# A change to a kernel

A Trainium2 kernel in Tile for eight cores. Each change is traced through the code before it is run; then its result is given, and at the end why.

## The inputs

From the reference program:

~~~python
kernel_name = 'mk_adaln_d1_jaxref_r2_8aa7f7'
_drawn_inputs = setup_float32
def setup_float32(seed: int=0):
    np.random.seed(seed)
    _w = jnp.asarray
    def _L0_attn_setup():
        import jax, jax.numpy as jnp
        import numpy as np
        B, S, E, H = (2, 1024, 1024, 16)
        D = E // H
        key = jax.random.key(0)
        ks = jax.random.split(key, 5)
        scale = 0.02
        return {'x': jax.random.normal(ks[0], (B, S, E), dtype=jnp.float32), 'Wq': jax.random.normal(ks[1], (E, E), dtype=jnp.float32) * scale, 'Wk': jax.random.normal(ks[2], (E, E), dtype=jnp.float32) * scale, 'Wv': jax.random.normal(ks[3], (E, E), dtype=jnp.float32) * scale, 'Wo': jax.random.normal(ks[4], (E, E), dtype=jnp.float32) * scale, 'bo': jnp.zeros((E,), dtype=jnp.float32)}
    _L0_attn_in = _L0_attn_setup()
    def _L0_ffn_setup():
        import jax, jax.numpy as jnp
        import numpy as np
        K = 2
        SCALING = 16.0 / 16.0
        key = jax.random.key(0)
        ks = jax.random.split(key, 7)
        B, T, D, O, E, R = (2, 2048, 1024, 1024, 8, 16)
        return {'x': jax.random.normal(ks[0], (B, T, D), dtype=jnp.float32), 'W': jax.random.normal(ks[1], (O, D), dtype=jnp.float32) * (1.0 / np.sqrt(D)), 'b': jax.random.normal(ks[2], (O,), dtype=jnp.float32) * 0.02, 'lora_A': jax.random.normal(ks[3], (E, R, D), dtype=jnp.float32) * (1.0 / np.sqrt(D)), 'lora_B': jax.random.normal(ks[4], (E, O, R), dtype=jnp.float32) * 0.02, 'gate_w': jax.random.normal(ks[5], (E, D), dtype=jnp.float32) * 0.02, 'gate_b': jax.random.normal(ks[6], (E,), dtype=jnp.float32) * 0.02}
    _L0_ffn_in = _L0_ffn_setup()
    _L0_c = _w((lambda *s: np.random.randn(*s).astype(np.float32) * 0.05)(4, 1024))
    _L0_wmod = _w((lambda *s: np.random.randn(*s).astype(np.float32) * 0.05)(1024, 6 * 1024) * 1024 ** (-0.5))
    _d = {'L0_attn_x': _L0_attn_in['x'], 'L0_attn_Wq': _L0_attn_in['Wq'], 'L0_attn_Wk': _L0_attn_in['Wk'], 'L0_attn_Wv': _L0_attn_in['Wv'], 'L0_attn_Wo': _L0_attn_in['Wo'], 'L0_attn_bo': _L0_attn_in['bo'], 'L0_ffn_W': _L0_ffn_in['W'], 'L0_ffn_b': _L0_ffn_in['b'], 'L0_ffn_lora_A': _L0_ffn_in['lora_A'], 'L0_ffn_lora_B': _L0_ffn_in['lora_B'], 'L0_ffn_gate_w': _L0_ffn_in['gate_w'], 'L0_ffn_gate_b': _L0_ffn_in['gate_b'], 'L0_c': _L0_c, 'L0_wmod': _L0_wmod}
    _x0 = _d['L0_attn_x']
    _d['L0_attn_x'] = jax.random.normal(jax.random.fold_in(jax.random.key(0), 1), (4, 1024, 1024), dtype=_x0.dtype)
    del _x0
    return _d
def setup_float32(seed=0):
    import zlib
    import numpy as np
    out = dict(_drawn_inputs(seed))
    spreads = {'L0_attn_bo': (0.0, 1.046)}
    factors = {'L0_attn_Wq': 8.0,
     'L0_attn_Wk': 8.0,
     'L0_attn_Wv': 5.798,
     'L0_attn_Wo': 5.807,
     'L0_ffn_b': 37.982,
     'L0_ffn_lora_A': 4.06,
     'L0_ffn_lora_B': 4.047,
     'L0_ffn_gate_w': 4.643,
     'L0_ffn_gate_b': 43.445}
    for name, (base, spread) in spreads.items():
        noise = np.random.default_rng([zlib.crc32(name.encode()), seed]).standard_normal(out[name].shape)
        drawn = base * np.exp(spread * noise) if base else spread * noise
        out[name] = jnp.asarray(drawn.astype(out[name].dtype))
    for name, factor in factors.items():
        out[name] = (out[name] * factor).astype(out[name].dtype)
    return out
def setup_inputs():
    return {k: jnp.asarray(v).astype(jnp.bfloat16) for k, v in setup_float32(0).items()}
~~~

## The kernel

This version passes the check below. Parts that the changes do not touch are left out, as marked.

~~~python
import concourse.bass as bass
import concourse.tile as tile
from concourse import mybir
from concourse.libnrt import (
    PhysicalAddress,
    TRN2_NUM_CORES_PER_NODE,
    get_dma_mask_from_physical,
    logical_to_physical_core_id,
)
from concourse.kernels.custom_comms.operand import DstId, remote_transfer
BF = mybir.dt.bfloat16
HF = mybir.dt.float16
F32 = mybir.dt.float32
ALU = mybir.AluOpType
ACTF = mybir.ActivationFunctionType
AX = mybir.AxisListType
ENG = mybir.EngineType
GROUPS = [list(range(8))]
BATCH = ("core_a", "core_b")
def input_shard_spec():
    return {
        "L0_attn_x": (BATCH, None, None),
        "L0_attn_Wq": ("hbm", None),
        "L0_attn_Wk": ("hbm", None),
        "L0_attn_Wv": ("hbm", None),
    }
def _arm_addr(arm, rank):
    lg = arm.logical % TRN2_NUM_CORES_PER_NODE
    return logical_to_physical_core_id(
        lg - lg % 8 + rank, arm.node_id_4 & 1, trn_type="TRN2"
    )
def p2p(tc, tcc, plan, idle=None):
    for arm in tc.SwitchCoreId([ENG.Pool], n=2 * TRN2_NUM_CORES_PER_NODE):
        lg = arm.logical % TRN2_NUM_CORES_PER_NODE
        rank = lg % 8
        me = logical_to_physical_core_id(lg, arm.node_id_4 & 1, trn_type="TRN2")
        taken, transfers = 0, []
        for dst, src_ap, dst_ap, sem, n in plan(rank):
            pd = _arm_addr(arm, dst)
            free = get_dma_mask_from_physical(me, pd) & ~taken
            eng = [e for e in range(16) if free >> e & 1][:n]
            assert len(eng) == n
            mask = sum(1 << e for e in eng)
            taken |= mask
            pa = PhysicalAddress.from_phys(pd)
            transfers.append(
                remote_transfer(
                    dst_ids=[DstId(rid=pa.rid, pnc=pa.pnc)],
                    dma_engine_mask=mask,
                    remote_sem=sem.sem,
                    src=src_ap,
                    dst=dst_ap,
                )
            )
        if transfers:
            tcc.remote_dma_fused(transfers)
        else:
            tcc.wait_entry_barrier(synchronizes=[idle])
def kernel(tc, ins, outs):
    nc = tc.nc
    x = ins["L0_attn_x"]
    Wq, Wk, Wv, Wo = (ins["L0_attn_" + n] for n in ("Wq", "Wk", "Wv", "Wo"))
    bo, W, bf = ins["L0_attn_bo"], ins["L0_ffn_W"], ins["L0_ffn_b"]
# ... lines 64 to 67 left out
    V, S, G, T = nc.vector, nc.scalar, nc.gpsimd, nc.tensor
# ... lines 69 to 71 left out
    def open_pool(p):
        o = p.__enter__()
        stack.append(p)
        return o
    def close_pool(n=1):
        for _ in range(n):
            stack.pop().__exit__(None, None, None)
    P = open_pool(tc.sbuf_pool(name="P", bufs=1))
    S.preload_act_table_set("natural_log_exp_and_others")
    eps_t = P.tile([128, 1], F32, name="eps_t")
    V.memset(eps_t[:], 1e-5)
    one_t = P.tile([128, 1], F32, name="one_t")
    V.memset(one_t[:], 1.0)
    Q = open_pool(tc.sbuf_pool(name="Q", bufs=1))
    H = open_pool(tc.sbuf_pool(name="H", bufs=1))
    A = open_pool(tc.sbuf_pool(name="A", bufs=1))
    psM = open_pool(tc.psum_pool(name="psM", bufs=4))
    psX = open_pool(tc.psum_pool(name="psX", bufs=4))
    def ps_m(shape, dt, name):
        return psM.tile(shape, dt, name=name, tag="mm")
    xall = Q.tile([128, 8, 1024], BF, name="xall", offset=0)
    xh = Q.tile([128, 8, 1024], HF, name="xh", offset=16384)
    c_sb = P.tile([32, 128], BF, name="c_sb")
# ... lines 95 to 97 left out
    for j in range(2):
        wm1.append(P.tile([128, 4, 256], BF, name="wm1", tag="nat", bufs=8))
# ... lines 100 to 103 left out
    def nat(src, name, shape=(128, 1024), pool=None):
        t = (pool or P).tile(list(shape), BF, name=name, tag="nat", bufs=8)
        dmas.append(nc.sync.dma_start(out=t[:], in_=src))
        return t
    for i in range(8):
        nc.sync.dma_start(out=xall[:, i, :], in_=x[0, i * 128 : (i + 1) * 128, :])
    wqk, wm2 = {}, []
    def load_weights():
        first = len(dmas)
# ... lines 113 to 119 left out
        for d in dmas[first:]:
            tc.add_manual_dep(
# ... lines 122 to 125 left out
    ident = P.tile([128, 128], BF, name="ident")
    identf = P.tile([128, 128], F32, name="identf")
# ... lines 128 to 133 left out
    identh = P.tile([128, 128], HF, name="identh")
    G.tensor_copy(out=identh[:], in_=identf[:])
    cmask = P.tile([128, 128], F32, name="cmask")
# ... lines 137 to 141 left out
    cmaskT = P.tile([128, 128], F32, name="cmaskT")
# ... lines 143 to 147 left out
    iota8 = P.tile([128, 8], F32, name="iota8")
    for i in range(8):
        G.memset(iota8[:, i : i + 1], float(i))
    sc_e = P.tile([32, 128], F32, name="sc_e")
    sc_b = P.tile([32, 3, 128], BF, name="sc_b")
    scT = P.tile([128, 8, 3, 4], BF, name="scT")
    def silu():
        S.activation(sc_e[:], c_sb[:], ACTF.Exp, scale=-1.0)
        V.tensor_scalar_add(sc_e[:], sc_e[:], 1.0)
        V.reciprocal(sc_e[:], sc_e[:])
        G.tensor_tensor(out=sc_e[:], in0=sc_e[:], in1=c_sb[:], op=ALU.mult)
        for w in range(3):
            G.tensor_copy(out=sc_b[:, w, :], in_=sc_e[:])
            if w < 2:
                G.tensor_tensor(out=sc_e[:], in0=sc_e[:], in1=sc_b[:, w, :], op=ALU.subtract)
        scT_ps = ps_m([128, 3, 32], BF, "scT_ps")
        for w in range(3):
            T.transpose(scT_ps[:, w, :], sc_b[:, w, :], ident[0:32, 0:32])
        S.copy(out=scT[:], in_=scT_ps[:].rearrange("p w (b k) -> p k w b", b=4))
    modR1 = P.tile([128, 8, 2], F32, name="modR1")
    modR2 = P.tile([128, 8, 4], F32, name="modR2")
    def modulation(wm, nt, modR, name, psum):
# ... lines 170 to 178 left out
        ms = P.tile([128, nt, 4], F32, name=name + "_s")
        V.tensor_copy(out=ms[:], in_=pm[:, :, 2, :])
        V.tensor_tensor(out=ms[:], in0=pm[:, :, 1, :], in1=ms[:], op=ALU.add)
        mo = P.tile([128, 8, nt], F32, name=name + "_o")
# ... lines 183 to 193 left out
    WqT = H.tile([128, 8, 512], BF, name="WqT")
    WkT = H.tile([128, 8, 512], BF, name="WkT")
    WvT = H.tile([128, 8, 512], BF, name="WvT")
    hT = H.tile([128, 8, 1024], HF, name="hT")
    def transpose_rows(src, dst, o, psum, eng):
        pt = psum([128, 8, 128], BF, "pt")
        for kt in range(8):
            T.transpose(pt[:, kt, :], src[:, kt * 128 : (kt + 1) * 128], ident[:])
        if eng is S:
            S.copy(out=dst[:, :, o * 128 : (o + 1) * 128], in_=pt[:])
        else:
            eng.tensor_copy(out=dst[:, :, o * 128 : (o + 1) * 128], in_=pt[:])
    def rsqrt(o, var):
        S.activation(o, var, ACTF.Ln, bias=eps_t[:, 0:1])
        S.activation(o, o, ACTF.Exp, scale=-0.5)
    def ln_stats(xt, pool):
        st = pool.tile([128, 2, 6], F32, name="st", tag="st", bufs=3)
        for u in range(2):
            V.bn_stats(out=st[:, u, :], in_=xt[:, u * 512 : (u + 1) * 512])
        mv = pool.tile([128, 2], F32, name="mv", tag="mv", bufs=3)
        V.bn_aggr(out=mv[:], in_=st[:])
        rs = pool.tile([128, 1], F32, name="rs", tag="rs", bufs=3)
        rsqrt(rs[:], mv[:, 1:2])
        return mv, rs
    def ln_apply(xt, xn, mv, rs, pool, eng):
        if eng is S:
            nb = pool.tile([128, 1], F32, name="nb", tag="nb", bufs=3)
# ... lines 221 to 230 left out
    sc_a = P.tile([128, 8], F32, name="sc_a")
    def transpose_x(hf, who):
        for e2 in range(4):
            pt = psX.tile([128, 2, 4, 128], HF, name="ptx", tag="x")
            for u in range(2):
                et = e2 * 2 + u
                for i in range(4):
                    T.transpose(
                        pt[:, u, i, :], xh[:, hf * 4 + i, et * 128 : (et + 1) * 128], identh[:]
                    )
            for u in range(2):
                et = e2 * 2 + u
                o_ap = hT[:, et, hf * 512 : (hf + 1) * 512]
                i_ap = pt[:, u, :, :].rearrange("p i t -> p (i t)")
                if who[e2] == "V":
                    V.tensor_scalar(
                        out=o_ap, in0=i_ap, scalar1=sc_a[:, et : et + 1],
                        scalar2=mod1[:, et : et + 1], op0=ALU.mult, op1=ALU.add,
                    )
                else:
                    S.activation(
                        o_ap, i_ap, ACTF.Identity, bias=mod1[:, et : et + 1],
                        scale=sc_a[:, et : et + 1],
                    )
    rs8 = P.tile([128, 8], F32, name="rs8")
    mv8 = P.tile([128, 8, 2], F32, name="mv8")
    def stats_v(i):
        st = P.tile([128, 2, 6], F32, name="st", tag="st", bufs=8)
        for u in range(2):
            V.bn_stats(out=st[:, u, :], in_=xall[:, i, u * 512 : (u + 1) * 512])
        V.bn_aggr(out=mv8[:, i, :], in_=st[:])
    def stats_s(i):
        sm = P.tile([128, 2], F32, name="sm", tag="sm", bufs=4)
        S.activation(xh[:, i, :], xall[:, i, :], ACTF.Identity, scale=1.0 / 1024, accum_out=mv8[:, i, 0:1])
        S.mul(out=sm[:, 0:1], in_=mv8[:, i, 0:1], mul=-1.0)
        S.activation(xh[:, i, :], xall[:, i, :], ACTF.Square, bias=sm[:, 0:1], accum_out=sm[:, 1:2])
        S.mul(out=mv8[:, i, 1:2], in_=sm[:, 1:2], mul=1.0 / 1024)
    def rstd(hf):
        sl = slice(hf * 4, hf * 4 + 4)
        rsqrt(rs8[:, sl], mv8[:, sl, 1])
    nb8 = P.tile([128, 8], F32, name="nb8")
    def apply_g(i):
        G.tensor_scalar(
            out=nb8[:, i : i + 1], in0=mv8[:, i, 0:1], scalar1=rs8[:, i : i + 1], scalar2=-1.0,
            op0=ALU.mult, op1=ALU.mult,
        )
        G.tensor_scalar(
            out=xh[:, i, :], in0=xall[:, i, :], scalar1=rs8[:, i : i + 1], scalar2=nb8[:, i : i + 1],
            op0=ALU.mult, op1=ALU.add,
        )
    def apply_v(i):
        V.tensor_scalar(
            out=xh[:, i, :], in0=xall[:, i, :], scalar1=mv8[:, i, 0:1], scalar2=rs8[:, i : i + 1],
            op0=ALU.subtract, op1=ALU.mult,
        )
    sc_f = P.tile([128, 8], F32, name="sc_f")
    gates = {}
    def mod_late():
        mod2 = modulation(lambda kt: wm2[kt // 2][:, kt % 2, :], 4, modR2, "mod2", ps_m)
        gates["m"] = mod2
    def mod_late_vecs():
        mod2 = gates["m"]
        G.tensor_scalar_add(sc_f[:], mod2[:, 16:24], 1.0)
        for c, name in ((0, "g_a"), (3, "g_f")):
            m = mod2[:, c * 8 : (c + 1) * 8]
            g = P.tile([128, 8], F32, name=name)
            s = P.tile([128, 8], F32, name=name + "s")
            G.tensor_scalar(out=s[:], in0=m, scalar1=0.0, scalar2=2.0, op0=ALU.is_ge, op1=ALU.mult)
            G.tensor_scalar_add(s[:], s[:], -1.0)
            G.tensor_tensor(out=g[:], in0=s[:], in1=m, op=ALU.mult)
            G.tensor_scalar_max(g[:], g[:], 0.25)
            G.tensor_tensor(out=g[:], in0=g[:], in1=s[:], op=ALU.mult)
            gates[name] = g
    Vt = A.tile([128, 8, 8, 65], HF, name="Vt")
    mx = A.tile([128, 4, 2, 8], F32, name="mx")
    ctxT = P.tile([128, 4, 1024], HF, name="ctxT")
    ctxall = P.tile([128, 8, 512], HF, name="ctxall")
    qk2 = {}
    ka_t = [A.tile([65, 2, 1024], HF, name=f"ka{i}") for i in range(3)]
    qa_t = [A.tile([65, 2, 1024], HF, name=f"qa{i}") for i in range(3)]
    units = []
    def place(lst, a, b):
        tot = float(sum(c for c, _ in lst))
        acc = 0.0
        for c, f in lst:
            units.append((a + (b - a) * acc / tot, len(units), f))
            acc += c
    def proj_qk(hp):
        res = []
        for n in range(2):
            for nm, WT_, aug in (("q", WqT, qa_t), ("k", WkT, ka_t)):
                st = {}
                def first(nm=nm, WT_=WT_, n=n, st=st):
                    if n == 0:
                        qk2[nm, hp] = A.tile([128, 1024], HF, name=nm + "p", tag=nm + "p", bufs=2)
                    st["ps"] = ps_m([128, 512], F32, "mm")
                    mms(nm, WT_, n, st, 0)
                def mms(nm, WT_, n, st, k0):
                    for kt in range(k0, k0 + 4):
                        T.matmul(
                            st["ps"][:], lhsT=WT_[:, kt, hp * 128 : (hp + 1) * 128],
                            rhs=hT[:, kt, n * 512 : (n + 1) * 512],
                            start=(kt == 0), stop=(kt == 7),
                        )
                def second(nm=nm, WT_=WT_, n=n, st=st, aug=aug):
                    mms(nm, WT_, n, st, 4)
                    t = qk2[nm, hp]
                    sl = t[:, n * 512 : (n + 1) * 512]
                    if nm == "q":
                        S.mul(out=sl, in_=st["ps"][:], mul=0.125)
                    else:
                        S.copy(out=sl, in_=st["ps"][:])
                    if n == 1:
                        for u in range(2):
                            nc.sync.dma_start(
                                out=aug[hp % 3][0:64, u, :], in_=t[u * 64 : (u + 1) * 64, :]
                            )
                res += [(2048, first), (2048, second)]
        return res
    def proj_v():
        res = []
        for i in range(8):
            st = {}
            def mms(k0, i, st):
                for kt in range(k0, k0 + 4):
                    T.matmul(
                        st["ps"][:], lhsT=hT[:, kt, i * 128 : (i + 1) * 128],
                        rhs=WvT[:, kt, :], start=(kt == 0), stop=(kt == 7),
                    )
            def first(i=i, st=st):
                st["ps"] = ps_m([128, 512], F32, "mm")
                mms(0, i, st)
            def second(i=i, st=st):
                mms(4, i, st)
                S.copy(out=Vt[:, i, :, 0:64], in_=st["ps"][:].rearrange("p (h d) -> p h d", h=8))
            res += [(2048, first), (2048, second)]
        return res
    def pass1(hp):
        def unit(rows):
            q, k = qk2["q", hp], qk2["k", hp]
            ps = psA.tile([128, 2, 1024], F32, name="p1", tag="p1")
            c0, spans = 0, []
            for i in rows:
                n = 128 * (i + 1)
                d = 0
                while d < n:
                    w = min(n - d, 512 - (c0 + d) % 512)
                    for u in range(2):
                        T.matmul(
                            ps[:, u, c0 + d : c0 + d + w],
                            lhsT=q[u * 64 : (u + 1) * 64, i * 128 : (i + 1) * 128],
                            rhs=k[u * 64 : (u + 1) * 64, d : d + w], start=True, stop=True,
                        )
                    d += w
                spans.append((i, c0, c0 + n))
                c0 += n
            for i, a, b in spans:
                dg = ps[:, :, b - 128 : b]
                V.tensor_tensor(
                    out=dg, in0=dg, in1=cmask[:].unsqueeze(1).broadcast_to([128, 2, 128]), op=ALU.add
                )
            for i, a, b in spans:
                V.tensor_reduce(out=mx[:, hp, :, i], in_=ps[:, :, a:b], axis=AX.X, op=ALU.max)
        return [
            (128 * sum(i + 1 for i in rows), lambda rows=rows: unit(rows))
            for rows in ((7,), (6, 0), (5, 1), (4, 2), (3,))
        ] + [(1, lambda: neg_max(hp))]
    nmbs = {}
    def neg_max(hp):
        nmbs[hp] = A.tile([128, 16], HF, name="nmb", tag="nmb", bufs=2)
        V.tensor_scalar_mul(nmbs[hp][:], mx[:, hp].rearrange("p u i -> p (u i)"), -1.0 / 64)
    def max_rows(hp):
        nmb = nmbs[hp]
        pm = ps_m([16, 128], HF, "pm")
        T.transpose(pm[:], nmb[:], identh[:])
        mr = A.tile([16, 128], HF, name="mr", tag="mr", bufs=2)
        V.tensor_copy(out=mr[:], in_=pm[:])
        for u in range(2):
            nc.sync.dma_start(
                out=qa_t[hp % 3][64:65, u, :].rearrange("o (i t) -> o i t", i=8),
                in_=mr[u * 8 : (u + 1) * 8, :],
            )
    OFF = [1024]
    for j in range(8):
        OFF.append(OFF[-1] + 1024 - 128 * (j + 1))
    PTs, ctxs = {}, {}
    def scores(h):
        hp, u = h // 2, h % 2
        qa, ka = qa_t[hp % 3], ka_t[hp % 3]
        dms = {}
        def diag(j4):
            if j4 == 0:
                PTs[h] = A.tile([128, OFF[8]], BF, name="PT", tag="PT", bufs=2)
            ps = ps_m([128, 512], F32, "p2")
            for jj in range(4):
                sl = slice((j4 * 4 + jj) * 128, (j4 * 4 + jj + 1) * 128)
                T.matmul(
                    ps[:, jj * 128 : (jj + 1) * 128], lhsT=ka[:, u, sl], rhs=qa[:, u, sl],
                    start=True, stop=True,
                )
            dm = dms[j4] = A.tile([128, 4, 128], F32, name="dm", tag="dm", bufs=2)
            dv = dm[:].rearrange("p j t -> p (j t)")
            S.copy(out=dv, in_=ps[:])
            G.tensor_tensor(
                out=dm[:], in0=dm[:], in1=cmaskT[:].unsqueeze(1).broadcast_to([128, 4, 128]), op=ALU.add,
            )
        def diag_exp(j4):
            S.activation(
                PTs[h][:, j4 * 512 : (j4 + 1) * 512], dms[j4][:].rearrange("p j t -> p (j t)"), ACTF.Exp
            )
        def off(b):
            ps = ps_m([128, 512], F32, "p2")
            lo = 1024 + b * 512
            for j in range(8):
                s, e = max(lo, OFF[j]), min(lo + 512, OFF[j + 1])
                if s < e:
                    q0 = 128 * (j + 1) + s - OFF[j]
                    T.matmul(
                        ps[:, s - lo : e - lo], lhsT=ka[:, u, j * 128 : (j + 1) * 128],
                        rhs=qa[:, u, q0 : q0 + e - s], start=True, stop=True,
                    )
            S.activation(PTs[h][:, lo : lo + 512], ps[:], ACTF.Exp)
        offs = [(512, lambda b=b: off(b)) for b in range(7)]
        dg = [(512, lambda: diag(0)), (512, lambda: diag(1))]
        ex = [(1, lambda: diag_exp(0)), (1, lambda: diag_exp(1))]
        return dg[:1] + offs[:2] + dg[1:] + offs[2:4] + ex[:1] + offs[4:] + ex[1:]
    def values(h):
        hp, u = h // 2, h % 2
        def half_(hf):
            if u == 0 and hf == 0:
                ctxs[hp] = A.tile([128, 8, 128], HF, name="ctx", tag="ctx", bufs=2)
            PT, ctx = PTs[h], ctxs[hp]
            av = ps_m([128, 4, 65], F32, "av")
            for ii in range(4):
                i = hf * 4 + ii
                for j in range(i + 1):
                    o0 = OFF[j] + (i - j - 1) * 128 if j < i else j * 128
                    T.matmul(
                        av[:, ii, :], lhsT=PT[:, o0 : o0 + 128], rhs=Vt[:, j, h, :],
                        start=(j == 0), stop=(j == i),
                    )
            rc = A.tile([128, 4], F32, name="rc", tag="rc", bufs=3)
            V.reciprocal(rc[:], av[:, :, 64])
            V.tensor_tensor(
                out=ctx[:, hf * 4 : hf * 4 + 4, u * 64 : (u + 1) * 64],
                in0=av[:, :, 0:64], in1=rc[:].unsqueeze(2).broadcast_to([128, 4, 64]),
                op=ALU.mult,
            )
        return [(650, lambda: half_(0)), (1690, lambda: half_(1))]
    cx = {}
    def open_ctx():
        cx["cm"] = tc.collective(replica_groups=GROUPS, shared_outs=[ctxall[:]], sems=4, stream="ctx")
        cx["cc"] = cx["cm"].__enter__()
    def send_ctx(hp):
        pt = ps_m([128, 8, 128], HF, "ptc")
        for i in range(8):
            T.transpose(pt[:, i, :], ctxs[hp][:, i, :], identh[:])
        V.tensor_copy(out=ctxT[:, hp, :], in_=pt[:].rearrange("p i t -> p (i t)"))
        def plan(rank):
            g = rank % 2
            return [
                (rank - g + d, ctxT[:, hp, d * 512 : (d + 1) * 512], ctxall[:, 4 * g + hp, :], cx["cc"].sems[hp], 8)
                for d in range(2)
            ]
        p2p(tc, cx["cc"], plan)
        cx["cc"].wait_inc(cx["cc"].sems[hp], 16, acquire=[ctxall[:, hp, :], ctxall[:, 4 + hp, :]])
    def big_weight(src, dst, g):
        def one(o):
            t = nat(src[o * 128 : (o + 1) * 128, :], "wb")
            G.tensor_scalar(
                out=t[:], in0=t[:], scalar1=gates[g][:, o : o + 1], scalar2=1.0, op0=ALU.mult, op1=ALU.mult
            )
            transpose_rows(t, late[dst], o, ps_m, S if src is Wo else V)
        return [(1024, lambda o=o: one(o)) for o in range(8)]
    late = {}
    def ones():
        G.memset(Vt[:, :, :, 64:65], 1.0)
        for t in ka_t:
            G.memset(t[64:65, :, :], 64.0)
    def open_late():
        late["WoT"] = Q.tile([128, 8, 1024], BF, name="WoT", offset=0)
        late["WT"] = Q.tile([128, 8, 1024], BF, name="WT", offset=16384)
    AT = P.tile([128, 8, 136], BF, name="AT")
    lBT = P.tile([128, 1024], BF, name="lBT")
    gbb = P.tile([128, 2, 1024], F32, name="gbb")
    bcf = P.tile([128, 2, 8], F32, name="bcf")
    bch = P.tile([128, 2, 2, 8], BF, name="bch")
    gbc = P.tile([128, 8], F32, name="gbc")
    x1 = P.tile([128, 4, 1024], F32, name="x1")
    def bias_rows(u):
        brow = P.tile([8, 128], BF, name="brow", tag="brow", bufs=2)
        nc.sync.dma_start(out=brow[:], in_=(bo, bf)[u][:].rearrange("(k p) -> k p", p=128))
        pb = ps_m([128, 8], BF, "pb")
        T.transpose(pb[:], brow[:], ident[0:8, 0:8])
        V.tensor_tensor(out=bcf[:, u, :], in0=pb[:], in1=(gates["g_a"], gates["g_f"])[u][:], op=ALU.mult)
        V.tensor_copy(out=bch[:, u, 0, :], in_=bcf[:, u, :])
        V.tensor_tensor(out=bch[:, u, 1, :], in0=bcf[:, u, :], in1=bch[:, u, 0, :], op=ALU.subtract)
        for hf in range(2):
            pr = ps_m([128, 512], F32, "pr")
            for k4 in range(4):
                kt = hf * 4 + k4
                for w in range(2):
                    T.matmul(
                        pr[:, k4 * 128 : (k4 + 1) * 128],
                        lhsT=bch[:, u, w, kt : kt + 1].broadcast_to([128, 128]),
                        rhs=ident[:], start=(w == 0), stop=(w == 1),
                    )
            S.copy(out=gbb[:, u, hf * 512 : (hf + 1) * 512], in_=pr[:])
    def x1_prep(t):
        xr = nat(x[0, bass.ds(half * 512 + t * 128, 128), :], "xr")
        G.tensor_tensor(out=x1[:, t, :], in0=xr[:], in1=gbb[:, 0, :], op=ALU.add)
    def lora_prep():
        la = nat(lA[:, :, :].rearrange("e r d -> (e r) d"), "la")
        gwt = P.tile([8, 1024], BF, name="gwt", tag="nat", bufs=8)
        nc.sync.dma_start(out=gwt[:], in_=gw[:, :])
        transpose_rows(la, AT, 0, ps_m, V)
        pg = ps_m([128, 8, 8], BF, "pg")
        for kt in range(8):
            T.transpose(pg[:, kt, :], gwt[:, kt * 128 : (kt + 1) * 128], ident[0:8, 0:8])
        V.tensor_copy(out=AT[:, :, 128:136], in_=pg[:])
    def lora_prep_b():
        lbn = P.tile([128, 8, 8, 16], BF, name="lbn", tag="nat", bufs=8)
# ... lines 553 to 556 left out
        for ot in range(8):
            G.tensor_scalar(
                out=lbn[:, ot, :, :], in0=lbn[:, ot, :, :], scalar1=gates["g_f"][:, ot : ot + 1], scalar2=1.0,
                op0=ALU.mult, op1=ALU.mult,
            )
        pl = ps_m([128, 8, 128], BF, "pl")
        for ot in range(8):
            T.transpose(pl[:, ot, :], lbn[:, ot, :, :].rearrange("p e r -> p (e r)"), ident[:])
        V.tensor_copy(out=lBT[:], in_=pl[:].rearrange("p o t -> p (o t)"))
        gbr = P.tile([128, 8], BF, name="gbr")
        nc.sync.dma_start(out=gbr[:], in_=gb_[:].unsqueeze(0).broadcast_to([128, 8]))
        V.tensor_copy(out=gbc[:], in_=gbr[:])
    def w_late(kind, o):
        if kind == "v":
            t = nat(Wv[o * 128 : (o + 1) * 128, :], "wv")
            transpose_rows(t, WvT, o, ps_m, V)
        else:
            if (kind, o) in wqk:
                t = wqk[kind, o]
            else:
                t = nat((Wq if kind == "q" else Wk)[o * 128 : (o + 1) * 128, :], "wqk")
            transpose_rows(t, WqT if kind == "q" else WkT, o, ps_m, V)
    def one(f, at, *a):
        place([(1, lambda: f(*a))], at, at)
    one(w_late, 3, "q", 1)
    one(w_late, 5, "k", 1)
    one(mod_late, 7)
    place(proj_qk(1), 9.5, 19)
    place(pass1(0), 10, 28)
    one(max_rows, 33.5, 0)
    for o in range(4):
        one(w_late, 11 + 2 * o, "v", o)
    one(mod_late_vecs, 17)
    one(ones, 17.5)
    one(open_ctx, 18)
    one(open_late, 18)
    place(proj_v(), 19.5, 41)
    place(big_weight(Wo, "WoT", "g_a"), 21, 39)
    one(w_late, 37, "q", 2)
    one(w_late, 38.5, "k", 2)
    place(pass1(1), 30, 46)
    one(max_rows, 51.5, 1)
    place(proj_qk(2), 41, 50)
    one(w_late, 44, "q", 3)
    one(w_late, 47, "k", 3)
    place(pass1(2), 50, 65)
    one(max_rows, 70, 2)
    place(proj_qk(3), 52, 66)
    place(pass1(3), 67, 82)
    one(max_rows, 87, 3)
    one(bias_rows, 26, 0)
    one(bias_rows, 28, 1)
    for t in range(4):
        one(x1_prep, 30 + 2 * t, t)
    place(big_weight(W, "WT", "g_f"), 86, 113)
    one(lora_prep, 76)
    one(lora_prep_b, 86)
    for h in range(8):
        a = 40 + 8.6 * h
        place(scores(h), a, a + 8.3)
        place(values(h), a + 10.5, a + 13)
        if h % 2:
            one(send_ctx, a + 15, h // 2)
    head = proj_qk(0)
    with tc.manual_schedule(engines={ENG.PE, ENG.DVE, ENG.Activation, ENG.Pool}):
        silu()
        for i in range(4):
            stats_v(i)
        mod1 = modulation(lambda kt: wm1[kt // 4][:, kt % 4, :], 2, modR1, "mod1", ps_m)
        load_weights()
        rstd(0)
# ... lines 628 to 637 left out
        transpose_x(0, "SVSS")
        transpose_rows(wqk["q", 0], WqT, 0, ps_m, V)
        transpose_rows(wqk["k", 0], WkT, 0, ps_m, V)
        apply_v(4)
        apply_v(5)
        apply_g(6)
        apply_v(7)
        for _, f in head[:4]:
            f()
        transpose_x(1, "SVSV")
    close_pool()
    psA = open_pool(tc.psum_pool(name="psA", bufs=1, reuse_waits="tile"))
    units.sort(key=lambda z: (z[0], z[1]))
    with tc.manual_schedule(engines={ENG.PE, ENG.DVE, ENG.Activation, ENG.Pool}):
        for _, f in head[4:]:
            f()
        for _, _, f in units:
            f()
    cx["cm"].__exit__(None, None, None)
    close_pool(3)
    close_pool()
    F = open_pool(tc.sbuf_pool(name="F", bufs=1, reuse_waits="tile"))
    psZ = open_pool(tc.psum_pool(name="psZ", bufs=8, reuse_waits="tile"))
    def ps_z(shape, dt, name):
        return psZ.tile(shape, dt, name=name, tag="z")
    recvb = F.tile([128, 4, 8, 1024], BF, name="recvb")
    PIECES = [(0, 0, 1024), (1, 0, 1024), (2, 0, 1024), (3, 0, 512), (3, 512, 768), (3, 768, 1024)]
    ccx = tc.collective(replica_groups=GROUPS, shared_outs=[recvb[:]], sems=len(PIECES), stream="out")
    cc = ccx.__enter__()
    NINC = 3 * 16 + 4 * 8
    ybs = {}
    def send_y(p, yb):
        t, lo, hi = PIECES[p]
        def plan(rank):
            if rank == 0:
                return []
            return [(0, yb[:, lo:hi], recvb[:, t, rank, lo:hi], cc.sems[p], 16 if rank < 4 else 8)]
        p2p(tc, cc, plan, recvb[:, t, 0, lo:hi])
    def arrivals(p):
        t, lo, hi = PIECES[p]
        for arm in tc.SwitchCoreId([ENG.Pool, ENG.SP], n=2 * TRN2_NUM_CORES_PER_NODE):
            if arm.logical % 8 == 0:
                o = out[:, :, lo:hi].rearrange("b (g t p) e -> t p (b g) e", g=2, t=4)[t]
                nc.sync.dma_start(out=o[:, 0, :], in_=ybs[t][:, lo:hi])
                cc.wait_inc(cc.sems[p], NINC, acquire=[recvb[:, t, 1:8, lo:hi]])
                nc.sync.dma_start(out=o[:, 1:8, :], in_=recvb[:, t, 1:8, lo:hi])
    po = {}
    def out_a(t, kts, first, last):
        for hf in range(2):
            if first:
                po[t, hf] = ps_z([128, 512], F32, "po")
            ps = po[t, hf]
            ks = [g * 4 + hp for hp in kts for g in range(2)]
            for n, kt in enumerate(ks):
                T.matmul(
                    ps[:], lhsT=ctxall[:, kt, t * 128 : (t + 1) * 128],
                    rhs=late["WoT"][:, kt, hf * 512 : (hf + 1) * 512],
                    start=(first and n == 0), stop=(last and n == len(ks) - 1),
                )
            if last:
                sl = x1[:, t, hf * 512 : (hf + 1) * 512]
                V.tensor_tensor(out=sl, in0=ps[:], in1=sl, op=ALU.add)
    def ffn_ln(t):
        xn = F.tile([128, 1024], HF, name="xn", tag="xn", bufs=3)
        mv, rs = ln_stats(x1[:, t, :], F)
        ln_apply(x1[:, t, :], xn[:], mv, rs, F, V)
        G.tensor_tensor(out=x1[:, t, :], in0=x1[:, t, :], in1=gbb[:, 1, :], op=ALU.add)
        return xn
    def ffn_t(xn):
        h2 = F.tile([128, 8, 128], HF, name="h2", tag="h2", bufs=3)
        for u in range(2):
            pt = ps_z([128, 4, 128], HF, "pth")
            for k4 in range(4):
                kt = u * 4 + k4
                T.transpose(pt[:, k4, :], xn[:, kt * 128 : (kt + 1) * 128], identh[:])
            for k4 in range(4):
                kt = u * 4 + k4
                if u:
                    V.tensor_scalar(
                        out=h2[:, kt, :], in0=pt[:, k4, :], scalar1=sc_f[:, kt : kt + 1],
                        scalar2=gates["m"][:, 8 + kt : 9 + kt], op0=ALU.mult, op1=ALU.add,
                    )
                else:
                    S.activation(
                        h2[:, kt, :], pt[:, k4, :], ACTF.Identity, bias=gates["m"][:, 8 + kt : 9 + kt],
                        scale=sc_f[:, kt : kt + 1],
                    )
        return h2
    def ffn_pa(t, h2):
        pa = ps_z([128, 136], F32, "pa")
        for kt in range(8):
            T.matmul(pa[:], lhsT=h2[:, kt, :], rhs=AT[:, kt, :], start=(kt == 0), stop=(kt == 7))
        return pa
    def ffn_g(pa):
        lg = F.tile([128, 8], F32, name="lg", tag="lg", bufs=2)
        V.tensor_tensor(out=lg[:], in0=pa[:, 128:136], in1=gbc[:], op=ALU.add)
        m8 = F.tile([128, 8], F32, name="m8", tag="m8", bufs=2)
        V.max(out=m8[:], in_=lg[:])
        ix = F.tile([128, 8], mybir.dt.uint32, name="ix", tag="ix", bufs=2)
        V.max_index(out=ix[:], in_max=m8[:], in_values=lg[:])
        ixf = F.tile([128, 2], F32, name="ixf", tag="ixf", bufs=2)
        V.tensor_copy(out=ixf[:], in_=ix[:, 0:2])
        ge = F.tile([128, 4], F32, name="ge", tag="ge", bufs=2)
        S.activation(ge[:, 2:3], m8[:, 0:1], ACTF.Exp, scale=-1.0, bias=m8[:, 1:2])
        S.activation(ge[:, 3:4], ge[:, 2:3], ACTF.Ln, bias=one_t[:, 0:1])
        S.activation(ge[:, 0:1], ge[:, 3:4], ACTF.Exp, scale=-1.0)
        S.activation(ge[:, 1:2], ge[:, 0:1], ACTF.Identity, scale=-1.0, bias=one_t[:, 0:1])
        gt = F.tile([128, 2, 8], F32, name="gt", tag="gt", bufs=2)
        for u in range(2):
            V.tensor_scalar(
                out=gt[:, u, :], in0=iota8[:], scalar1=ixf[:, u : u + 1], scalar2=ge[:, u : u + 1],
                op0=ALU.is_equal, op1=ALU.mult,
            )
        V.tensor_tensor(out=gt[:, 0, :], in0=gt[:, 0, :], in1=gt[:, 1, :], op=ALU.add)
        xa = F.tile([128, 8, 16], HF, name="xa", tag="xa", bufs=2)
        V.tensor_tensor(
            out=xa[:], in0=pa[:, 0:128].rearrange("p (e r) -> p e r", e=8),
            in1=gt[:, 0, :].unsqueeze(2).broadcast_to([128, 8, 16]), op=ALU.mult,
        )
        return xa
    def ffn_x(xa):
        pxa = ps_z([128, 128], HF, "pxa")
        T.transpose(pxa[:], xa[:].rearrange("p e r -> p (e r)"), identh[:])
        xaT = F.tile([128, 128], HF, name="xaT", tag="xaT", bufs=2)
        V.tensor_copy(out=xaT[:], in_=pxa[:])
        return xaT
    def ffn_b(t, h2, hf):
        ps = ps_z([128, 512], F32, "py")
        for kt in range(8):
            T.matmul(
                ps[:], lhsT=h2[:, kt, :], rhs=late["WT"][:, kt, hf * 512 : (hf + 1) * 512],
                start=(kt == 0), stop=False,
            )
        return ps
    def ffn_c(t, pss, xaT, hfs):
        if hfs[0] == 0:
            ybs[t] = F.tile([128, 1024], BF, name="yb", tag="yb", bufs=4)
        yb = ybs[t]
        for hf in hfs:
            T.matmul(
                pss[hf][:], lhsT=xaT[:], rhs=lBT[:, hf * 512 : (hf + 1) * 512], start=False, stop=True
            )
        for p, (tt, lo, hi) in enumerate(PIECES):
            if tt != t or not hfs[0] * 512 <= lo < hfs[-1] * 512 + 512:
                continue
            c = lo
            while c < hi:
                e = min(hi, (c // 512 + 1) * 512)
                V.tensor_tensor(
                    out=yb[:, c:e], in0=pss[c // 512][:, c % 512 : (e - 1) % 512 + 1],
                    in1=x1[:, t, c:e], op=ALU.add,
                )
                c = e
            send_y(p, yb)
    def run(l):
        for _, f in l:
            f()
    with tc.manual_schedule(engines={ENG.PE, ENG.DVE, ENG.Activation, ENG.Pool}):
        xn, h2, xa = {}, {}, {}
        out_a(0, (0, 1, 2), True, False)
        out_a(1, (0, 1, 2), True, False)
        out_a(0, (3,), False, True)
        xn[0] = ffn_ln(0)
        out_a(1, (3,), False, True)
        xn[1] = ffn_ln(1)
        out_a(2, (0, 1, 2, 3), True, True)
        h2[0] = ffn_t(xn[0])
        xn[2] = ffn_ln(2)
        out_a(3, (0, 1, 2, 3), True, True)
        xa[0] = ffn_g(ffn_pa(0, h2[0]))
        for t in range(4):
            pss = {0: ffn_b(t, h2[t], 0)}
            if t < 3:
                h2[t + 1] = ffn_t(xn[t + 1])
            xaT = ffn_x(xa[t])
            if t == 3:
                ffn_c(t, pss, xaT, (0,))
            pss[1] = ffn_b(t, h2[t], 1)
            if t < 3:
                pa = ffn_pa(t + 1, h2[t + 1])
            ffn_c(t, pss, xaT, (0, 1) if t < 3 else (1,))
            if t < 3:
                xa[t + 1] = ffn_g(pa)
            if t < 1:
                xn[t + 3] = ffn_ln(t + 3)
    for p in range(len(PIECES)):
        arrivals(p)
    ccx.__exit__(None, None, None)
    while stack:
        close_pool()
~~~

## The check

Each version is built for the chip and then run in the instruction-level simulator with its race detector on. The run must end, and the outputs must be finite and agree with the reference within bounds. A version can fail by a data race, a semaphore race, a deadlock, NaN or inf, wrong values, a read of memory that it has not written, or a refusal by the build. The simulator fills memory that was never written with NaN and refuses most reads of bytes that still belong to an earlier tile. Tile gives a tile its slot at its first write; tiles of one tag take their slots in the order in which the code first writes them, while other ready work may be reordered; a deadlock over slots is found when the kernel is built.

## Change 1, to the kernel above

~~~diff
--- before.py
+++ after.py
@@ -308,13 +308,50 @@
     qk2 = {}
     ka_t = [A.tile([65, 2, 1024], HF, name=f"ka{i}") for i in range(3)]
     qa_t = [A.tile([65, 2, 1024], HF, name=f"qa{i}") for i in range(3)]
-    units = []
-    def place(lst, a, b):
-        tot = float(sum(c for c, _ in lst))
-        acc = 0.0
-        for c, f in lst:
-            units.append((a + (b - a) * acc / tot, len(units), f))
-            acc += c
+    clk = {"PE": 0.0, "V": 0.0, "S": 0.0, "G": 0.0}
+    ready = {}
+    ring, ring_n = [0.0] * 4, [0]
+    p1_free = [0.0]
+    class Unit:
+        def __init__(self, f, pe, post=(), bank=None, need=(), give=None, lat=0.0):
+            self.f, self.pe, self.post, self.bank = f, pe, post, bank
+            self.need, self.give, self.lat = need, give, lat
+        def start(self):
+            t = clk["PE"]
+            for n in self.need:
+                t = max(t, ready.get(n, 1e9))
+            if self.bank in ("g", "open"):
+                t = max(t, ring[ring_n[0] % 4])
+            if self.bank == "p1":
+                t = max(t, p1_free[0])
+            return t
+        def issue(self):
+            t = self.start()
+            if self.pe:
+                clk["PE"] = t + self.pe
+            e = t + self.pe
+            for eng, d in self.post:
+                if eng == "*":
+                    eng = pick()
+                    d = d if eng == "V" else 1.5 * d
+                    self.eng = {"V": V, "S": S}[eng]
+                e = clk[eng] = max(clk[eng], e + 0.2) + d
+            if self.bank in ("g", "open"):
+                slot = ring_n[0] % 4
+                ring_n[0] += 1
+                ring[slot] = 1e9 if self.bank == "open" else e + 0.1
+                if self.bank == "open":
+                    open_slot.append(slot)
+            elif self.bank == "close":
+                ring[open_slot.pop(0)] = e + 0.1
+            elif self.bank == "p1":
+                p1_free[0] = e + 0.1
+            if self.give:
+                ready[self.give] = e + self.lat
+            self.f(self) if self.post and self.post[0][0] == "*" else self.f()
+    open_slot = []
+    def pick():
+        return "V" if max(clk["V"], clk["PE"]) <= max(clk["S"], clk["PE"]) + 0.3 else "S"
     def proj_qk(hp):
         res = []
         for n in range(2):
@@ -345,7 +382,11 @@
                             nc.sync.dma_start(
                                 out=aug[hp % 3][0:64, u, :], in_=t[u * 64 : (u + 1) * 64, :]
                             )
-                res += [(2048, first), (2048, second)]
+                g = f"qk{hp}" if n == 1 and nm == "k" else None
+                res += [
+                    Unit(first, 1.05, bank="open", need=[f"w{hp}"] if hp else []),
+                    Unit(second, 1.05, [("S", 0.5)], bank="close", give=g, lat=0.2),
+                ]
         return res
     def proj_v():
         res = []
@@ -363,7 +404,10 @@
             def second(i=i, st=st):
                 mms(4, i, st)
                 S.copy(out=Vt[:, i, :, 0:64], in_=st["ps"][:].rearrange("p (h d) -> p h d", h=8))
-            res += [(2048, first), (2048, second)]
+            res += [
+                Unit(first, 1.05, bank="open", need=["wv"]),
+                Unit(second, 1.05, [("S", 0.5)], bank="close", give="V" if i == 7 else None),
+            ]
         return res
     def pass1(hp):
         def unit(rows):
@@ -391,10 +435,17 @@
                 )
             for i, a, b in spans:
                 V.tensor_reduce(out=mx[:, hp, :, i], in_=ps[:, :, a:b], axis=AX.X, op=ALU.max)
+            if rows == (3,):
+                neg_max(hp)
         return [
-            (128 * sum(i + 1 for i in rows), lambda rows=rows: unit(rows))
-            for rows in ((7,), (6, 0), (5, 1), (4, 2), (3,))
-        ] + [(1, lambda: neg_max(hp))]
+            Unit(
+                lambda rows=rows: unit(rows), pe, [("V", dve)], "p1", [f"qk{hp}"],
+                f"nm{hp}" if rows == (3,) else None, 0.3,
+            )
+            for rows, pe, dve in (
+                ((7,), 0.8, 2.7), ((6, 0), 0.75, 3.2), ((5, 1), 0.75, 3.2), ((4, 2), 0.75, 3.2), ((3,), 0.5, 1.9)
+            )
+        ]
     nmbs = {}
     def neg_max(hp):
         nmbs[hp] = A.tile([128, 16], HF, name="nmb", tag="nmb", bufs=2)
@@ -450,9 +501,15 @@
                         rhs=qa[:, u, q0 : q0 + e - s], start=True, stop=True,
                     )
             S.activation(PTs[h][:, lo : lo + 512], ps[:], ACTF.Exp)
-        offs = [(512, lambda b=b: off(b)) for b in range(7)]
-        dg = [(512, lambda: diag(0)), (512, lambda: diag(1))]
-        ex = [(1, lambda: diag_exp(0)), (1, lambda: diag_exp(1))]
+        need = [f"m{hp}"] + ([f"av{h - 2}"] if h > 1 else [])
+        offs = [Unit(lambda b=b: off(b), 0.33, [("S", 0.48)], "g", need, f"pt{h}") for b in range(7)]
+        dg = [
+            Unit(lambda j=j: diag(j), 0.27, [("S", 0.48), ("G", 1.3)], "g", need, f"dm{h}{j}", 0.2)
+            for j in range(2)
+        ]
+        ex = [
+            Unit(lambda j=j: diag_exp(j), 0, [("S", 0.52)], None, [f"dm{h}{j}"], f"pt{h}") for j in range(2)
+        ]
         return dg[:1] + offs[:2] + dg[1:] + offs[2:4] + ex[:1] + offs[4:] + ex[1:]
     def values(h):
         hp, u = h // 2, h % 2
@@ -476,7 +533,10 @@
                 in0=av[:, :, 0:64], in1=rc[:].unsqueeze(2).broadcast_to([128, 4, 64]),
                 op=ALU.mult,
             )
-        return [(650, lambda: half_(0)), (1690, lambda: half_(1))]
+        return [
+            Unit(lambda: half_(0), 0.35, [("V", 0.6)], "g", [f"pt{h}", "V"]),
+            Unit(lambda: half_(1), 0.9, [("V", 0.6)], "g", [f"pt{h}", "V"], f"av{h}"),
+        ]
     cx = {}
     def open_ctx():
         cx["cm"] = tc.collective(replica_groups=GROUPS, shared_outs=[ctxall[:]], sems=4, stream="ctx")
@@ -494,14 +554,6 @@
             ]
         p2p(tc, cx["cc"], plan)
         cx["cc"].wait_inc(cx["cc"].sems[hp], 16, acquire=[ctxall[:, hp, :], ctxall[:, 4 + hp, :]])
-    def big_weight(src, dst, g):
-        def one(o):
-            t = nat(src[o * 128 : (o + 1) * 128, :], "wb")
-            G.tensor_scalar(
-                out=t[:], in0=t[:], scalar1=gates[g][:, o : o + 1], scalar2=1.0, op0=ALU.mult, op1=ALU.mult
-            )
-            transpose_rows(t, late[dst], o, ps_m, S if src is Wo else V)
-        return [(1024, lambda o=o: one(o)) for o in range(8)]
     late = {}
     def ones():
         G.memset(Vt[:, :, :, 64:65], 1.0)
@@ -566,57 +618,108 @@
         gbr = P.tile([128, 8], BF, name="gbr")
         nc.sync.dma_start(out=gbr[:], in_=gb_[:].unsqueeze(0).broadcast_to([128, 8]))
         V.tensor_copy(out=gbc[:], in_=gbr[:])
-    def w_late(kind, o):
-        if kind == "v":
-            t = nat(Wv[o * 128 : (o + 1) * 128, :], "wv")
-            transpose_rows(t, WvT, o, ps_m, V)
+    rows, queue, taken = {}, [], [0]
+    def stage(key, src, gate=None):
+        queue.append((key, src, gate))
+    def prefetch(upto):
+        while taken[0] < min(upto, len(queue)):
+            key, src, _ = queue[taken[0]]
+            rows[key] = nat(src, key[0])
+            taken[0] += 1
+    def used():
+        rows["n"] = rows.get("n", 0) + 1
+        prefetch(rows["n"] + 7)
+    def rowT(key, dst, o):
+        def f(u):
+            d = dst if not isinstance(dst, str) else late[dst]
+            transpose_rows(rows[key], d, o, ps_m, u.eng)
+            used()
+        return f
+    def scale(key, g, o):
+        def f():
+            t = rows[key]
+            G.tensor_scalar(
+                out=t[:], in0=t[:], scalar1=gates[g][:, o : o + 1], scalar2=1.0, op0=ALU.mult, op1=ALU.mult
+            )
+        return f
+    fill, pool_q = [], []
+    def simple_w(kind, o, give):
+        if o != 1 or kind == "v":
+            src = {"q": Wq, "k": Wk, "v": Wv}[kind]
+            stage((kind, o), src[o * 128 : (o + 1) * 128, :])
+            f = rowT((kind, o), {"q": WqT, "k": WkT, "v": WvT}[kind], o)
         else:
-            if (kind, o) in wqk:
-                t = wqk[kind, o]
-            else:
-                t = nat((Wq if kind == "q" else Wk)[o * 128 : (o + 1) * 128, :], "wqk")
-            transpose_rows(t, WqT if kind == "q" else WkT, o, ps_m, V)
-    def one(f, at, *a):
-        place([(1, lambda: f(*a))], at, at)
-    one(w_late, 3, "q", 1)
-    one(w_late, 5, "k", 1)
-    one(mod_late, 7)
-    place(proj_qk(1), 9.5, 19)
-    place(pass1(0), 10, 28)
-    one(max_rows, 33.5, 0)
+            def f(u):
+                transpose_rows(wqk[kind, o], {"q": WqT, "k": WkT}[kind], o, ps_m, u.eng)
+        fill.append(Unit(f, 0.53, [("*", 0.6)], "g", give=give, lat=0.2))
+    def gated_w(src, name, g):
+        res = []
+        for o in range(8):
+            key = (name, o)
+            stage(key, src[o * 128 : (o + 1) * 128, :], g)
+            pool_q.append(Unit(scale(key, g, o), 0, [("G", 1.1)], None, ["gates"], f"sc{name}{o}", 0.2))
+            pool_q[-1].key = key
+            res.append(Unit(rowT(key, name, o), 0.53, [("*", 0.6)], "g", [f"sc{name}{o}"]))
+        return res
+    simple_w("q", 1, None)
+    simple_w("k", 1, "w1")
+    fill.append(Unit(mod_late, 0.9, [("V", 0.4)], "g", give="mod2", lat=5.0))
+    fill.extend(proj_qk(1))
     for o in range(4):
-        one(w_late, 11 + 2 * o, "v", o)
-    one(mod_late_vecs, 17)
-    one(ones, 17.5)
-    one(open_ctx, 18)
-    one(open_late, 18)
-    place(proj_v(), 19.5, 41)
-    place(big_weight(Wo, "WoT", "g_a"), 21, 39)
-    one(w_late, 37, "q", 2)
-    one(w_late, 38.5, "k", 2)
-    place(pass1(1), 30, 46)
-    one(max_rows, 51.5, 1)
-    place(proj_qk(2), 41, 50)
-    one(w_late, 44, "q", 3)
-    one(w_late, 47, "k", 3)
-    place(pass1(2), 50, 65)
-    one(max_rows, 70, 2)
-    place(proj_qk(3), 52, 66)
-    place(pass1(3), 67, 82)
-    one(max_rows, 87, 3)
-    one(bias_rows, 26, 0)
-    one(bias_rows, 28, 1)
-    for t in range(4):
-        one(x1_prep, 30 + 2 * t, t)
-    place(big_weight(W, "WT", "g_f"), 86, 113)
-    one(lora_prep, 76)
-    one(lora_prep_b, 86)
+        simple_w("v", o, "wv" if o == 3 else None)
+    fv = proj_v()
+    fill.extend(fv[:8])
+    fill.append(Unit(lambda: (mod_late_vecs(), open_ctx(), ones(), open_late()), 0, [("G", 9.0)], None, ["mod2"], "gates"))
+    fill.extend(fv[8:])
+    simple_w("q", 2, None)
+    simple_w("k", 2, "w2")
+    fill.extend(proj_qk(2))
+    fill.append(Unit(lambda: bias_rows(0), 1.3, [("S", 1.0)], "g", ["gates"]))
+    fill.append(Unit(lambda: bias_rows(1), 1.3, [("S", 1.0)], "g", ["gates"], "bias"))
+    fill.extend(gated_w(Wo, "WoT", "g_a"))
+    simple_w("q", 3, None)
+    simple_w("k", 3, "w3")
+    fill.extend(proj_qk(3))
+    fill.extend(gated_w(W, "WT", "g_f"))
+    fill.append(Unit(lora_prep, 0.9, [("V", 0.8)], "g"))
+    fill.append(Unit(lora_prep_b, 0.6, [("V", 0.7)], "g", ["gates"]))
+    p1s = [u for hp in range(4) for u in pass1(hp)]
+    pms = [
+        Unit(lambda hp=hp: max_rows(hp), 0.1, [("V", 0.2)], "g", [f"nm{hp}"], f"m{hp}", 2.6) for hp in range(4)
+    ]
+    heads = []
     for h in range(8):
-        a = 40 + 8.6 * h
-        place(scores(h), a, a + 8.3)
-        place(values(h), a + 10.5, a + 13)
-        if h % 2:
-            one(send_ctx, a + 15, h // 2)
+        sc, vl = scores(h), (values(h - 1) if h else [])
+        heads += sc[:6] + vl + sc[6:]
+        if h % 2 == 0 and h:
+            heads.append(
+                Unit(lambda hp=h // 2 - 1: send_ctx(hp), 0.6, [("V", 0.7)], "g", [f"av{h - 1}"])
+            )
+    heads += values(7) + [Unit(lambda: send_ctx(3), 0.6, [("V", 0.7)], "g", ["av7"])]
+    xq = [Unit(lambda t=t: x1_prep(t), 0, [("G", 2.4)], None, ["bias"]) for t in range(4)]
+    def merge():
+        streams = [pms, p1s, heads, fill]
+        while any(streams):
+            best = None
+            for pr, st in enumerate(streams):
+                if not st:
+                    continue
+                t = st[0].start()
+                late_ = max(0.0, t - clk["PE"] - 0.05)
+                if pr == 2 and late_ == 0 and clk["S"] > clk["PE"] + 1.5:
+                    late_ = clk["S"] - clk["PE"] - 1.5
+                if best is None or late_ < best[0]:
+                    best = (late_, st)
+            assert best[0] < 1e8
+            best[1].pop(0).issue()
+            if clk["G"] <= clk["PE"]:
+                for st in (xq, pool_q):
+                    if st and st[0].start() <= clk["PE"] and (st is xq or st[0].key in rows):
+                        st.pop(0).issue()
+                        break
+        for st in (xq, pool_q):
+            while st:
+                st.pop(0).issue()
     head = proj_qk(0)
     with tc.manual_schedule(engines={ENG.PE, ENG.DVE, ENG.Activation, ENG.Pool}):
         silu()
@@ -642,17 +745,16 @@
         apply_v(5)
         apply_g(6)
         apply_v(7)
-        for _, f in head[:4]:
-            f()
+        for u in head[:4]:
+            u.issue()
         transpose_x(1, "SVSV")
     close_pool()
     psA = open_pool(tc.psum_pool(name="psA", bufs=1, reuse_waits="tile"))
-    units.sort(key=lambda z: (z[0], z[1]))
     with tc.manual_schedule(engines={ENG.PE, ENG.DVE, ENG.Activation, ENG.Pool}):
-        for _, f in head[4:]:
-            f()
-        for _, _, f in units:
-            f()
+        for u in head[4:]:
+            u.issue()
+        prefetch(4)
+        merge()
     cx["cm"].__exit__(None, None, None)
     close_pool(3)
     close_pool()
@@ -794,17 +896,14 @@
             f()
     with tc.manual_schedule(engines={ENG.PE, ENG.DVE, ENG.Activation, ENG.Pool}):
         xn, h2, xa = {}, {}, {}
-        out_a(0, (0, 1, 2), True, False)
-        out_a(1, (0, 1, 2), True, False)
-        out_a(0, (3,), False, True)
+        every = (0, 1, 2, 3)
+        out_a(0, every, True, True)
         xn[0] = ffn_ln(0)
-        out_a(1, (3,), False, True)
+        out_a(1, every, True, True)
+        h2[0] = ffn_t(xn[0])
         xn[1] = ffn_ln(1)
-        out_a(2, (0, 1, 2, 3), True, True)
-        h2[0] = ffn_t(xn[0])
-        xn[2] = ffn_ln(2)
-        out_a(3, (0, 1, 2, 3), True, True)
         xa[0] = ffn_g(ffn_pa(0, h2[0]))
+        out_a(2, every, True, True)
         for t in range(4):
             pss = {0: ffn_b(t, h2[t], 0)}
             if t < 3:
@@ -818,8 +917,10 @@
             ffn_c(t, pss, xaT, (0, 1) if t < 3 else (1,))
             if t < 3:
                 xa[t + 1] = ffn_g(pa)
-            if t < 1:
-                xn[t + 3] = ffn_ln(t + 3)
+            if t < 2:
+                xn[t + 2] = ffn_ln(t + 2)
+            if t == 0:
+                out_a(3, every, True, True)
     for p in range(len(PIECES)):
         arrivals(p)
     ccx.__exit__(None, None, None)
~~~

### Trace

**Step 1. The diff in order.**
- `place` goes. `Unit`, `clk`, `ready`, `ring`, `p1_free` and `pick` come in, a Python timing model that chooses code order.
- `proj_qk`, `proj_v`, `pass1`, `scores` and `values` return `Unit`s with `need`/`give` names. They touch `mm` PSUM slots, `p1`, `ka_t`, `qa_t`, `Vt`.
- `neg_max` moves into the `(3,)` unit.
- `big_weight` and `w_late` become `stage`, `prefetch`, `rowT` and `scale`, on tag `nat` with 8 buffers.
- The fixed list of times becomes `fill`, `p1s`, `pms`, `heads`, `xq` and `pool_q`, joined by `merge`.
- Head units are now issued with `issue()`.
- The order of `out_a`, `ffn_ln` and `ffn_t` in the tail changes.

**Step 2. Names and calls.** `self.f(self) if self.post and self.post[0][0] == "*" else self.f()` passes the unit only to `rowT` and the two `simple_w` functions, which take `u`. `open_slot` is defined before any `issue()` runs. Nothing wrong there.

**Step 3. The open bank.** Can `merge` hit `assert best[0] < 1e8`? An `open` unit sets its ring slot to 1e9. Its partner has `bank="close"`, which `start()` never holds against the ring, and it is next in `fill`. It can always be chosen.

**Step 4. The `nat` slots.** `used()` calls `prefetch(rows["n"] + 7)`, so at most 7 staged rows are outstanding. `x1_prep` adds one `xr`, freed by the Pool add that precedes the next `xr` add. That is 8 at once if a freed slot can be taken by whichever tile comes next. `prefetch(4)` meets q1, k1 and the four `wm2` tiles still live; those are read early in `fill` without any staged row. The loads in `load_weights` are partly left out. On free slots there is no cycle visible. `la`, `gwt` and `lbn` come after the last W row.

**Step 5. Who writes row 64 of `ka_t`?** `scores` uses `lhsT=ka[:, u, sl]`, all 65 partitions. `proj_qk` fills only `aug[hp % 3][0:64, u, :]`. Row 64 is written solely by `G.memset(t[64:65, :, :], 64.0)` in `ones()`. Before, `ones` stood at 17.5 and the first scores at 40. Now `ones` is inside the `fill` unit that gives `"gates"`, after `fv[:8]`, while `scores` has `need = [f"m{hp}"] + ...`. Nothing in that list names `gates`. Does the model still put the unit first? The arithmetic must be run.

**Step 6. Head units.** Eight units of 1.05 bring PE to 8.4. The last close puts S at 8.4 + 0.2 + 0.5 = 9.1 and `qk0` at 9.3.

**Step 7. Merge, first trips.**
- q1: PE 8.93, V 9.73. k1: PE 9.46, V 10.33, `w1` 10.53.
- p1 (7,): PE 10.26, V 13.16, `p1_free` 13.26.
- `mod_late`: PE 11.16, V 13.56, `mod2` 18.56.
- Two units of `proj_qk(1)`: PE 13.26.
- p1 (6,0): PE 14.01, V 17.41, free 17.51.
- Four more: PE 18.21. p1 (5,1): PE 18.96, V 22.36, free 22.46.
- The last two: PE 21.06, `qk1` 21.96.

**Step 8. Middle trips.**
- v0 goes to S: PE 21.59, S 22.69. v1 and v2 go to V: PE 22.65, V 23.56.
- p1 (4,2): PE 23.40, V 26.80, free 26.90.
- v3 goes to S: PE 23.93, S 25.03, so `wv` is 25.23.
- fv0 starts at 25.23: PE 26.28. fv1: PE 27.33.
- p1 (3,): PE 27.83, V 28.03 + 1.9 = 29.93, `nm0` 30.23, free 30.03.
- fv2, fv3: PE 29.93. fv4: PE 30.98.

**Step 9. The deciding trips.** At 30.98 `pms[0]` is ready: PE 31.08, V 31.48, so `m0` = 31.48 + 2.6 = 34.08. p1 (7,) of hp 1: PE 31.88, V 34.78, free 34.88. fv5: PE 32.93; fv6: PE 33.98. Here the heads are 0.05 late and fv7 is not, so fv7 goes: PE 35.03, S 35.73. `fv[:8]` is now used up, and the next `fill` unit is the one with `ones()`.

At 35.03, p1 (6,0) has start 35.03 and lateness 0, and its stream precedes the rest: PE 35.78. Then the next `pms` entry waits for `nm1` and p1 waits for its bank. The first head, `diag(0)` of h = 0, needs `m0` = 34.08, and its ring slot was free at 30.73; lateness 0. The penalty `clk["S"] > clk["PE"] + 1.5` reads 35.73 > 37.28, false. The `ones` unit is also at lateness 0, but `best[0]` is replaced only on `late_ < best[0]`, and `heads` precedes `fill` in `streams`. So `diag(0)` is issued first.

**Step 10. What that order does.** Dependencies follow code order. The matmul of `diag(0)` reads `ka_t[0][64:65]` with no earlier writer; the later memset becomes a write that waits for this read, not one the read waits for. `qa_t[0]` row 64 comes from `max_rows(0)`, already issued, so only the `ka` row is missing. `ka_t[0]` has its slot by then, since the `proj_qk` transfers wrote partitions 0 to 63, and pool A has no earlier tile on those bytes among the printed lines. The bytes hold the simulator's NaN fill. The contraction runs over 65 partitions, so every output element adds NaN times the row-max entry. PSUM `ps`, then `dm` by `S.copy`, then `PT` by Exp become NaN.

**Step 11. Is the margin thin?** `m0` at 34.08 is a second of model time before 35.03, and a tie suffices for heads. The model is plain deterministic arithmetic and does not depend on the chip.

**Step 12. Other places.** `Vt`'s ones column has a different fate: `values` needs `"V"`, given by the last `proj_v` unit, which follows `ones` in `fill`. `send_ctx` needs `av1`, hence also follows `open_ctx`. In the tail, `out_a(3)` precedes `ffn_ln(3)`, called at t = 1, and `xn[2]` comes at t = 0 before `ffn_t(xn[2])` at t = 1; those reads have writers.

**Step 13. Weighing.** The unwritten row 64 is met on every schedule, because code order itself is wrong, and early in the second block. The slot question of step 4 is only possible. The read is of unwritten bytes, which the check fills with NaN rather than refuses, so the forecast is that NaN appears first in the scores; a report as an unwritten read is the near alternative.

Verdict before the run: it produces NaN or inf (chance of passing: 5 in 100).

### Result

The version read memory that it had not written, or went out of bounds.

~~~text
concourse.bass_interp.WorkerFailure: Worker process crashed during simulation: 1 (exit code 1), 2 (exit code 1), 3 (exit code 1), 4 (exit code 1), 5 (exit code 1), 6 (exit code 1), 7 (exit code 1), 8 (exit code 1)
Worker 1 raised RuntimeError: Attempt to read data for sbuf tensor ka0_189 (id: 37) accessed memory that's partially uninitialized
(The other workers' errors are in this exception's `raised`, and on stderr.)
~~~

## Trying a fix

Steps 5, 9 and 10 found it: `ka0_189` in Worker 1's message is `ka_t[0]`, partially uninitialized at row 64. The repair must put `ones()` before every score in code order; calling it before `merge()` does so without reordering any unit.

~~~diff
--- before.py
+++ after.py
@@ -670,5 +670,5 @@
     fv = proj_v()
     fill.extend(fv[:8])
-    fill.append(Unit(lambda: (mod_late_vecs(), open_ctx(), ones(), open_late()), 0, [("G", 9.0)], None, ["mod2"], "gates"))
+    fill.append(Unit(lambda: (mod_late_vecs(), open_ctx(), open_late()), 0, [("G", 9.0)], None, ["mod2"], "gates"))
     fill.extend(fv[8:])
     simple_w("q", 2, None)
@@ -754,4 +754,5 @@
         for u in head[4:]:
             u.issue()
+        ones()
         prefetch(4)
         merge()
~~~

Row 64 of all three `ka_t` tiles and the ones column of `Vt` are written before `merge()` emits a reader. The 9.0 charge stays, so the units keep the order that already built without a slot deadlock. The memsets touch no bytes that the transfers or copies write. The remaining risk is a later fault hidden so far, such as `proj_qk(3)` reusing `ka_t[0]`; roughly 30 of model PE time in `fill` should keep it behind `scores(1)`. Chance of passing: 85 in 100.

The patched version passed the check.

The pass confirms that `scores` needed `ones()` earlier in code order; the patched version was not run on a chip. It cures the fault with one call moved, and keeps the rest of the change. It gives up the memsets' place behind "gates", while the model still charges that unit 9.0. Naming "gates" in the `need` of `scores` is another repair (not run), with scores held back. The `proj_qk(3)` margin was counted, not tested alone.

## Why change 1 failed

The deciding rule is code order: Tile draws a read's edge from writes already traced, never from a later one, and row 64 has no other writer. That order came from the tie rule `if best is None or late_ < best[0]`, with `heads` listed before `fill`, since no `need` of `scores` for `h = 0` names "gates".

In the earlier passing kernel the sorted times kept `ones` first.

A chip could be harmed (not run): row 64 is a real contraction row, so whatever bytes lie there multiply the row-max entry, and softmax does not cancel a factor that differs from key to key.

The trace in hindsight. The trace found the right fault but predicted the wrong first symptom. Steps 5 to 9 decided it; recounted, 34.08, 35.03, 35.78 and 37.28 all hold.

Step 13 is false: "which the check fills with NaN rather than refuses". The read itself was refused. Step 10 is false for the same reason in "become NaN": the run stopped at the read, so no NaN reached `PT`.

Step 4 left a slot doubt open. The failing version itself reached simulation, and a deadlock over slots is found when the kernel is built, which settles it. The patched version keeps the same order of units and passed.

To carry over. When a fixed schedule gives way to units ordered by declared needs, list every writer of each operand row, constant rows included, and check that something puts that writer before each reader in code order: the reader's `need`, directly or through other units, an earlier place in the same list, a guard in the merge such as `st[0].key in rows`, or a call before all such units. A read of bytes with no earlier write can be refused at the read itself, before any NaN spreads.
